# A change to a kernel

A Trainium2 kernel in raw Bass. Each change is traced through the code before it is run; then its result is given, and at the end why.

## The inputs

From the reference program:

~~~python
kernel_name = 'mk_decoder_postln_d2_seqx_r4_1a5188'
~~~

The reference program's inputs, by name, type and shape:

~~~text
x: float32 [8, 256, 256]
ctx_1024: float32 [8, 256, 256]
fside_BxSxS2_0: float32 [8, 256, 256]
mask_Bx1xSxS2_ik1: int32 [8, 1, 256, 256]
mask_Bx1xSxS2_bk0: bool [8, 1, 256, 256]
L0_attn_Wz: float32 [4, 256, 64]
L0_attn_bz: float32 [4, 64]
L0_attn_Wh: float32 [4, 256, 64]
L0_attn_bh: float32 [4, 64]
L0_attn_Wg: float32 [256, 256]
L0_attn_bg: float32 [256]
L0_xattn_Wq: float32 [256, 256]
L0_xattn_bq: float32 [256]
L0_xattn_Wk: float32 [256, 256]
L0_xattn_bk: float32 [256]
L0_xattn_Wv: float32 [256, 256]
L0_xattn_bv: float32 [256]
L0_xattn_Wo: float32 [256, 256]
L0_xattn_bo: float32 [256]
L0_ffn_weight: float32 [256, 256]
L0_ffn_gamma: float32 [256]
L0_ffn_beta: float32 [256]
L1_attn_Wq: float32 [256, 256]
L1_attn_bq: float32 [256]
L1_attn_Wk: float32 [256, 256]
L1_attn_bk: float32 [256]
L1_attn_Wv: float32 [256, 256]
L1_attn_bv: float32 [256]
L1_attn_Wo: float32 [256, 256]
L1_attn_bo: float32 [256]
L1_attn_rel_k: float32 [41, 16]
L1_attn_rel_v: float32 [41, 16]
L1_xattn_Wk: float32 [256, 256]
L1_xattn_bk: float32 [256]
L1_xattn_Wq: float32 [256, 256]
L1_xattn_bq: float32 [256]
L1_xattn_Wv: float32 [256, 256]
L1_xattn_bv: float32 [256]
L1_xattn_Wo: float32 [256, 256]
L1_xattn_bo: float32 [256]
L1_ffn_w_gate: int32 [768, 256]
L1_ffn_w_up: int32 [768, 256]
L1_ffn_w_down: int32 [256, 768]
~~~

## The kernel

This version passes the check below. Parts that the changes do not touch are left out, as marked.

~~~python
from contextlib import ExitStack
import concourse.bass as bass
import numpy as np
from concourse import mybir
F32 = mybir.dt.float32
BF16 = mybir.dt.bfloat16
I32 = mybir.dt.int32
U8 = mybir.dt.uint8
ALU = mybir.AluOpType
ACT = mybir.ActivationFunctionType
AX = mybir.AxisListType
RMAX = bass.bass_isa.ReduceOp.max
RADD = bass.bass_isa.ReduceOp.add
P = 128
B, S, D = 8, 256, 256
H, DH = 16, 16
HID = 768
FT = D // P
TT = S // P
HT = HID // P
REL = 20
NREL = 2 * REL + 1
EPS = 1e-5
# ... lines 24 to 40 left out
WMATS = ["Wz", "Wh", "Wg", "x0_Wq", "x0_Wk", "x0_Wv", "x0_Wo", "ffn", "sa_Wq", "sa_Wk", "sa_Wv",
         "sa_Wo", "x1_Wq", "x1_Wk", "x1_Wv", "x1_Wo"]
def ge(eng, sem, value):
    if isinstance(value, int) and value <= 0:
        return
    eng.wait_ge(sem, value)
def hold(eng, sem, value):
    if isinstance(value, int) and value <= 0:
        return
    eng.wait_ge(sem, value)
    eng.nop(nofuse=True)
class Steps:
    def __init__(self, eng, sem, batch, per):
        self.eng, self.sem, self.start, self.per, self.n = eng, sem, batch * per, per, 0
# ... lines 55 to 57 left out
    def wait(self):
        self.eng.wait_ge(self.sem, self.start + self.n)
    def hold(self):
        hold(self.eng, self.sem, self.start + self.n)
    def end(self):
        assert self.n == self.per, (self.n, self.per)
def rolled(eng, body):
    body(0, True, False)
    body(1, True, True)
    with eng.Fori(2, B) as b:
        body(b, True, True)
    body(B, False, True)
def decoder_kernel(nc, xT, ctxT, fside, mask0, mask1, wmats, cols_d, rows_d, gb, gate_up, down,
                   ident_d, rel_k_d, rel_v_d, mix_d, consts_d, out):
    ctx = ExitStack()
    with ctx:
        def sb(name, shape, dt=F32):
            return ctx.enter_context(nc.sbuf_tensor(name, shape, dt))
        def sem(name):
            return nc.alloc_semaphore(name)
        bank = [ctx.enter_context(nc.psum_tensor(f"bank{i}", [P, 512], F32)) for i in range(8)]
        x_feat = sb("x_feat", [P, FT, B * S])
        x_tok = sb("x_tok", [P, B, TT, D])
        c_feat = sb("c_feat", [P, FT, B * S])
        w_all_mats = sb("w_all_mats", [P, len(WMATS), FT, D])
        W = {n: w_all_mats[:, i, :, :] for i, n in enumerate(WMATS)}
# ... lines 84 to 87 left out
        neghalf = sb("neghalf", [P, TT])
        q_heads = sb("q_heads", [P, H // FT, FT, S])
        q_full = sb("q_full", [P, FT, S])
        q_par = sb("q_par", [P, 2, 2, FT, S])
        k_two = sb("k_two", [P, 2, FT, S])
        v_two = sb("v_two", [P, 2, TT, H, VW])
        Sx = sb("Sx", [P, 2, TT, S])
        Pr = sb("Pr", [P, 2, TT, S])
# ... lines 96 to 98 left out
        at = sb("at", [P, TT, D])
        aT = sb("aT", [P, FT, S])
        bias_rep = sb("bias_rep", [P, D])
        y_sb = sb("y_sb", [P, TT, D])
        st = sb("st", [P, TT, 6])
        mv = sb("mv", [P, TT, 2])
        ve = sb("ve", [P, TT])
        rstd = sb("rstd", [P, TT])
        xn = sb("xn", [P, TT, D])
# ... lines 108 to 124 left out
        def batch(t, b):
            return t[:, :, bass.ds(b * S, S)]
        def norm_begin(dve, sem_steps, b, y_ready, y_ready_at, y, with_residual, res_scale=None,
                       parts=(0, 1, 2)):
# ... lines 129 to 157 left out
        def norm_end(dve, rstd_ready, b, xn_ready, free_waits, y=y_sb):
# ... lines 159 to 165 left out
        def keep_batch(pool, b, stat, rstd_ready, xn_ready, kept, steps=4):
# ... lines 167 to 183 left out
        def project_rows(pe, dst, src, w, done):
            for t in range(TT):
                for k in range(FT):
                    last = pe.matmul(dst[:, t * D:(t + 1) * D], src[:, k, t * P:(t + 1) * P],
                                     w[:, k, :], start=(k == 0), stop=(k == FT - 1))
            last.then_inc(done, 1)
        def glu_weights():
            return (dist[:, 0, 0:6, :].rearrange("p h s -> p (h s)").rearrange("p (k n) -> p k n", k=FT),
                    dist[:, 0, 6:12, :].rearrange("p h s -> p (h s)").rearrange("p (k n) -> p k n", k=FT),
                    dist[:, 1, 0:6, :])
        dist = sb("dist", [P, TT, H, S])
        ones_w = sb("ones_w", [P, P])
        bnd = sb("bnd", [P, TT, H * NBAND])
        dist_pairs = dist[:, :, :, :].rearrange("p t h s -> p t (h s)")\
            .rearrange("p t (e s v) -> p t e s v", e=H // 2, v=2)
        rw = sb("rw", [P, TT, H // FT // 2, RW, 2])
# ... lines 200 to 204 left out
        mix = sb("mix", [P, 2 * P])
        rel_mix = xn[0:2 * NBAND, :, :].rearrange("p t f -> p (t f)")
        den = sb("den", [P, 2, TT, H])
        rl_wide = sb("rl_wide", [P, TT, D])
# ... lines 209 to 213 left out
        glu_in = sem("glu_in")
# ... lines 215 to 223 left out
        with nc.Block(no_gpsimd_drain=True) as block:
            @block.sync
            def _(sp):
                sp.dma_start(x_feat[:, :, 0:S], xT[:, 0:S].rearrange("(k p) n -> p k n", p=P))\
                    .then_inc(loaded_x0, 16)
                for i, n in enumerate(WMATS[:3]):
                    sp.dma_start(W[n][:, :, :], wmats[i].rearrange("(k p) n -> p k n", p=P))\
                        .then_inc(loaded_gru, 16)
            @block.scalar
            def _(act):
                act.dma_start(cols[:, :], cols_d).then_inc(loaded_small, 16)
                act.dma_start(rows[:, :], rows_d).then_inc(loaded_small, 16)
                act.dma_start(ident[:, :], ident_d).then_inc(loaded_small, 16)
            @block.vector
            def _(dve):
                dve.memset(ones[:, :], 1.0).then_inc(const_made, 1)
                dve.memset(neghalf[:, :], -0.5).then_inc(const_made, 1)
                dve.memset(ones_w[:, :], 1.0).then_inc(const_made, 1)
                dve.memset(dist[:, 1, :, :], 0.0).then_inc(zeros_made, 1)
# ... lines 243 to 250 left out
        with nc.Block(no_gpsimd_drain=True) as block:
# ... lines 252 to 380 left out
            def _(pool):
                pool.wait_ge(const_made, 3)
                with pool.Fori(0, B) as b:
                    keep_batch(pool, b, g_stat, g_rstd, g_xn, g_kept, 3)
# ... lines 385 to 404 left out
        f_st = sb("ffn_st", [P, TT, 6])
        f_mv = sb("ffn_mv", [P, TT, 2])
        f_ve = sb("ffn_ve", [P, TT])
        f_rstd_sb = sb("ffn_rstd", [P, TT])
# ... lines 409 to 417 left out
        FF_EARLY = 3
# ... lines 419 to 432 left out
        def keep_context(act, i):
# ... lines 434 to 440 left out
            else:
                for m in range(FT):
                    last = act.activation(batch(c_feat, i - B)[:, m, :], context_bank(i)[:, m * S:(m + 1) * S],
                                          ACT.Identity, bias=col(f"x1_bk{m}"), scale=1.0)
            last.then_inc(kv_sb, 1)
# ... lines 446 to 550 stand in the diff
            s_ = lambda n: sem(f"{name}_{n}")
            q_mm, k_mm, v_mm, s_mm, t_mm, pv_mm, back_mm, at_mm, y_mm = (
                s_(n + "_mm") for n in ("q", "k", "v", "s", "t", "pv", "back", "at", "y"))
            q_sb, k_sb, v_sb, at_sb, ot_sb = (
                s_(n + "_sb") for n in ("q", "k", "v", "at", "ot"))
            q_split, bv_wide, bias_mm, bias_sb, biased = (
                s_(n) for n in ("q_split", "bv_wide", "bias_mm", "bias_sb", "biased"))
            pt_dve, pt_act = s_("pt_even_sb"), s_("pt_odd_sb")
            s_max, p_exp = s_("s_max"), s_("p_exp")
            n_steps, normed, y_steps, rstd_ready, kept = (
# ... lines 561 to 570 left out
            def head(j, g):
# ... lines 572 to 622 left out
                    def turn_back(t, tt):
                        for j in range(NQ):
                            last = pe.transpose(m_bank[:, j * P:(j + 1) * P],
                                                OTq[:, j, tt * P:(tt + 1) * P], ident[:, :])
                        last.then_inc(back_mm, 1)
# ... lines 628 to 735 left out
                    def exps(n, g):
                        for t in range(TT):
                            act.wait_ge(s_max, TT * (4 * n + g) + t + 1)
                            last = act.activation(rows_of(g, t), rows_of(g, t), ACT.Exp,
                                                  bias=mq[:, g, t:t + 1], scale=-1.0)
                        last.then_inc(p_exp, 1)
                    def turned(n, g):
                        act.wait_ge(t_mm, 4 * n + g + 1)
                        ge(act, pv_mm, n - 1)
                        act.activation(PTq[:, 4 * (n % 2) + g, :, :],
                                       t_bank[g % 2][:, :].rearrange("p (k q) -> p k q", k=TT),
                                       ACT.Copy).then_inc(pt_act, 1)
                    def copy_ot(n):
                        b, j = divmod(n, NQ)
                        act.wait_ge(pv_mm, n + 1)
                        ge(act, back_mm, TT * b)
                        act.activation(OTq[:, j, :], o_bank[:, 0:S], ACT.Copy).then_inc(ot_sb, 1)
# ... lines 753 to 759 left out
                    def turn_at(b):
                        act.wait_ge(at_mm, b + 1)
                        ge(act, y_mm, b)
                        act.activation(aT[:, :, :], m_bank[:, :].rearrange("p (f t) -> p f t", f=FT),
                                       ACT.Copy).then_inc(at_sb, 1)
# ... lines 765 to 1104 left out
        def attention_mask():
            name = "x1"
            wq, wo = (W[f"{name}_W{c}"] for c in "qo")
            s_ = lambda n: sem(f"{name}_{n}")
            q_mm, s_mm, t_mm, pv_mm, back_mm, at_mm, y_mm, xt_mm = (
                s_(n + "_mm") for n in ("q", "s", "t", "pv", "back", "at", "y", "xt"))
            q_sb, at_sb, xt_sb, ot_sb = (s_(n + "_sb") for n in ("q", "at", "xt", "ot"))
            v_in = [s_(f"v_in{i}") for i in range(2)]
            q_split, bv_wide, bias_mm, bias_sb, biased = (
                s_(n) for n in ("q_split", "bv_wide", "bias_mm", "bias_sb", "biased"))
            pt_dve, pt_act = s_("pt_even_sb"), s_("pt_odd_sb")
            s_max, p_exp = s_("s_max"), s_("p_exp")
# ... lines 1117 to 1122 stand in the diff
            PTq = q_heads
            OTq = w_all_mats[:, 0:2, :, :].rearrange("p i k n -> p (i k) n")
            rows_of = [Sx[:, :, :, :].rearrange("p a t k -> p (a t) k"),
                       Pr[:, :, :, :].rearrange("p a t k -> p (a t) k")]
            def head(j, g):
# ... lines 1128 to 1130 left out
            with nc.Block(no_gpsimd_drain=True) as block:
                @block.tensor
                def _(pe):
                    def scores(n):
# ... lines 1135 to 1155 left out
                    def weigh(n):
# ... lines 1157 to 1172 left out
                    def turn_back(t, tt):
                        for j in range(NQ):
# ... lines 1175 to 1233 stand in the diff
                            project_rows(pe, m_bank, aT, wo, y_mm)
                    def fourth_round(b, n):
                        turn(n, 0)
# ... lines 1237 to 1242 stand in the diff
                    pe.wait_ge(prep, 1)
                    project_q(0)
# ... lines 1245 to 1247 left out
                    pe.matmul(o_bank[:, 0:D], ones[:, :], row(f"{name}_bo"), start=False, stop=True)\
                        .then_inc(bias_mm, 1)
# ... lines 1250 to 1261 stand in the diff
                        for t in range(TT):
                            act.wait_ge(s_max, TT * (4 * n + g) + t + 1)
# ... lines 1264 to 1266 left out
                    def turned(n, g):
                        act.wait_ge(t_mm, 4 * n + g + 1)
                        ge(act, pv_mm, n - 1)
                        act.activation(PTq[:, 4 * (n % 2) + g, :, :],
                                       t_bank[g % 2][:, :].rearrange("p (k q) -> p k q", k=TT),
                                       ACT.Copy).then_inc(pt_act, 1)
                    def copy_ot(n):
                        b, j = divmod(n, NQ)
                        act.wait_ge(pv_mm, n + 1)
                        ge(act, back_mm, TT * b)
                        act.activation(OTq[:, j, :], o_bank[:, 0:S], ACT.Copy).then_inc(ot_sb, 1)
# ... lines 1278 to 1284 left out
                    def turn_x(b):
                        act.wait_ge(xt_mm, b + 1)
                        act.activation(batch(x_feat, b), m_bank[:, :].rearrange("p (f t) -> p f t", f=FT),
                                       ACT.Copy).then_inc(xt_sb, 1)
                    def turn_at(b):
                        act.wait_ge(at_mm, b + 1)
                        ge(act, y_mm, b)
                        act.activation(aT[:, :, :], m_bank[:, :].rearrange("p (f t) -> p f t", f=FT),
                                       ACT.Copy).then_inc(at_sb, 1)
                    act.wait_ge(prep, 1)
                    copy_q(0)
# ... lines 1296 to 1322 stand in the diff
                        b, j = divmod(n, NQ)
                        if j == 0 and g == 0:
# ... lines 1325 to 1328 left out
                        for t in range(TT):
                            dve.tensor_tensor_reduce(
                                out=rows_of(g, t), in0=s_bank[g][:, t * S:(t + 1) * S],
                                in1=bias_two[:, b % 2, t, :], scale=-1.0, scalar=3e38, op0=ALU.add,
                                op1=ALU.min, accum_out=mq[:, g, t:t + 1]).then_inc(s_max, 1)
                    def turned(n, g):
# ... lines 1335 to 1339 left out
                    def normalise(t, tt):
# ... lines 1341 to 1354 left out
                        last.then_inc(normed, 1)
                    qc = cols[:, COLS.index(f"{name}_bq0"):COLS.index(f"{name}_bq0") + 2]
                    dve.tensor_scalar(qb[:, 0:2], qc, INV_SCALE, None, ALU.mult).then_inc(prep, 1)
                    for m in range(FT):
# ... lines 1359 to 1391 stand in the diff
                        ge(pool, s_max, TT * H * (b - 1))
                        pool.wait_ge(mask_in, 16 * (b + 1))
# ... lines 1394 to 1401 left out
                    def add_biases(b):
# ... lines 1403 to 1406 left out
                        last.then_inc(biased, 1)
                    def normalise(t):
                        pool.wait_ge(y_steps, 4 * (t + 1))
# ... lines 1410 to 1412 left out
                        for i in range(TT):
# ... lines 1414 to 1431 stand in the diff
                        ge(sp, pv_mm, NQ * (b - 1))
# ... lines 1433 to 1442 left out
                    for i, w_ in enumerate((g, u)):
                        sp.dma_start(w_.bitcast(I32), gate_up[i].rearrange("(k p) n -> p k n", p=P))\
                            .then_inc(glu_in, 16)
                    sp.dma_start(d.bitcast(I32), down.rearrange("(k p) n -> p k n", p=P))\
                        .then_inc(glu_in, 16)
# ... lines 1448 to 1454 stand in the diff
            q_mm, k_mm, v_mm, s_mm, t_mm, pv_mm, u_mm, rt_mm, y_mm, xt_mm, r_mm, bt_mm = (
                s_(n + "_mm") for n in ("q", "k", "v", "s", "t", "pv", "u", "rt", "y", "xt", "r", "bt"))
            q_sb, k_sb, v_sb, rt_sb, xt_sb, ot_sb, r_sb, bt_sb = (
                s_(n + "_sb") for n in ("q", "k", "v", "rt", "xt", "ot", "r", "bt"))
            q_split, bv_wide, bias_mm, bias_sb, biased, prep = (
                s_(n) for n in ("q_split", "bv_wide", "bias_mm", "bias_sb", "biased", "prep"))
            pt_dve, pt_act = s_("pt_even_sb"), s_("pt_odd_sb")
            s_max, p_exp = s_("s_max"), s_("p_exp")
            inverted, normed, y_steps, rstd_ready, kept = (
# ... lines 1464 to 1476 left out
            OTr = w_all_mats[:, 0:2, :, :].rearrange("p i k n -> p (i k) n")
# ... lines 1478 to 1509 left out
            with nc.Block(no_gpsimd_drain=True) as block:
                @block.tensor
                def _(pe):
# ... lines 1513 to 1597 left out
                    def mix_heads(b, m):
# ... lines 1599 to 1612 stand in the diff
                            scores(n + 1)
                        if 1 <= b < B - 2:
                            if b >= 2:
                                pe.wait_ge(y_steps, 4 * (b - 2) + 1)
# ... lines 1617 to 1842 left out
                    def turn_x(b):
                        act.wait_ge(xt_mm, b + 1)
                        act.activation(batch(x_feat, b), m_bank[:, :].rearrange("p (f t) -> p f t", f=FT),
                                       ACT.Copy).then_inc(xt_sb, 1)
# ... lines 1847 to 2247 left out
        def sublayer(run, *args):
            mark = nc.snapshot_sems()
            run(*args)
            nc.clear_and_free_semaphores(nc.allocated_since(mark))
# ... lines 2252 to 2259 stand in the diff
def lay_out(x, ctx_1024, fside_BxSxS2_0, mask_Bx1xSxS2_ik1, mask_Bx1xSxS2_bk0, w):
    def mat(a):
# ... lines 2262 to 2284 left out
    mix = np.zeros((2, P, 2 * P), np.float32)
# ... lines 2286 to 2300 left out
    block = np.where(q >= REL - 1, (q - REL + 1) // (NPART + 1), 0)
# ... lines 2302 to 2319 left out
def kernel(x, ctx_1024, fside_BxSxS2_0, mask_Bx1xSxS2_ik1, mask_Bx1xSxS2_bk0, **w):
# ... lines 2321 to 2326 left out
    for name in _INS:
        a = np.ascontiguousarray(data[name])
        arrays[f"in_{name}"] = a
        args.append(nc.dram_tensor(f"in_{name}", a.shape, mybir.dt.from_np(a.dtype),
                                   kind="ExternalInput").ap())
    args.append(nc.dram_tensor("out_x", (B, S, D), F32, kind="ExternalOutput").ap())
# ... lines 2333 to 2335 left out
~~~

## The check

Each version is built for the chip and then run in the instruction-level simulator with its race detector on. The run must end, and the outputs must be finite and agree with the reference within bounds. A version can fail by a data race, a semaphore race, a deadlock, NaN or inf, wrong values, a read of memory that it has not written, or a refusal by the build. The simulator fills memory that was never written with NaN and refuses most reads of bytes that still belong to an earlier tile.

## Change 1, to the kernel above

~~~diff
--- before.py
+++ after.py
@@ -446,105 +446,6 @@
         def store_values(sp, b):
             sp.wait_ge(kv_sb, b + 1)
             sp.dma_start(values[b], v_stage[:, TT * (b % 4):TT * (b % 4 + 1), :, :]).then_inc(v_stored[b % 4], 16)
-        def swiglu():
-            s_ = lambda n: sem(f"glu_{n}")
-            g_mm, u_mm, th_sb, prod, h_sb, y_mm, n_steps, rstd2, xn_ready, stored, w_dq = (
-                s_(n) for n in ("gate_mm", "up_mm", "tanh", "product", "hidden", "y_mm", "n_steps", "rstd2",
-                                "xn", "stored", "w_dequant"))
-            wg, wu, wd = glu_weights()
-            tanh = [Sx[:, 0, :, :], Sx[:, 1, :, :]]
-            gt = [Pr[:, 0, :, 0:S], Pr[:, 1, :, 0:S]]
-            hid = dist[:, 1, 6:12, :]
-            PAIRS = HT // 2
-            g_banks, u_banks = bank[0:PAIRS], bank[5:5 + PAIRS]
-            with nc.Block(no_gpsimd_drain=True) as block:
-                @block.tensor
-                def _(pe):
-                    pe.wait_ge(w_dq, 3)
-                    def body(b, head, tail):
-                        if head:
-                            for j in range(PAIRS):
-                                for w_, banks, done, free in ((wg, g_banks, g_mm, prod),
-                                                              (wu, u_banks, u_mm, h_sb)):
-                                    ge(pe, free, PAIRS * (b - 1) + j + 1)
-                                    dst = banks[j]
-                                    for i in range(2):
-                                        for k in range(FT):
-                                            m = 2 * j + i
-                                            last = pe.matmul(dst[:, i * S:(i + 1) * S],
-                                                             w_[:, k, m * P:(m + 1) * P],
-                                                             x_feat[:, k, bass.ds(b * S, S)],
-                                                             start=(k == 0), stop=(k == FT - 1))
-                                    last.then_inc(done, 1)
-                                if j == 0 and tail:
-                                    down_product(b - 1)
-                        elif tail:
-                            down_product(b - 1)
-                    def down_product(t):
-                        pe.wait_ge(h_sb, PAIRS * (t + 1))
-                        ge(pe, n_steps, 4 * t - 3)
-                        for tt in range(TT):
-                            for k in range(HT):
-                                last = pe.matmul(bank[4][:, tt * D:(tt + 1) * D],
-                                                 hid[:, k, tt * P:(tt + 1) * P], wd[:, k, :],
-                                                 start=(k == 0), stop=(k == HT - 1))
-                        last.then_inc(y_mm, 1)
-                    rolled(pe, body)
-                @block.scalar
-                def _(act):
-                    def body(b):
-                        for j in range(PAIRS):
-                            n = PAIRS * b + j
-                            act.wait_ge(g_mm, n + 1)
-                            ge(act, prod, n if j == 0 else n - 1)
-                            act.activation(tanh[j % 2], g_banks[j][:, :].rearrange("p (i t) -> p i t", i=2),
-                                           ACT.Tanh, scale=0.5).then_inc(th_sb, 1)
-                    body(0)
-                    with act.Fori(1, B) as b:
-                        body(b)
-                @block.vector
-                def _(dve):
-                    def norm(t):
-                        norm_begin(dve, n_steps, t, y_mm, t + 1, bank[4], True)
-                        norm_end(dve, rstd2, t, xn_ready, [(stored, 16 * t)])
-                    for w_ in (wg, wu, wd):
-                        dve.tensor_scalar(w_, w_.bitcast(I32), 1.0 / 127.0, None, ALU.mult).then_inc(w_dq, 1)
-                    def body(b, head, tail):
-                        if head:
-                            for j in range(PAIRS):
-                                n = PAIRS * b + j
-                                dve.wait_ge(th_sb, n + 1)
-                                ge(dve, h_sb, n if j == 0 else n - 1)
-                                dve.scalar_tensor_tensor(
-                                    out=gt[j % 2], in0=tanh[j % 2], scalar=1.0,
-                                    in1=g_banks[j][:, :].rearrange("p (i t) -> p i t", i=2),
-                                    op0=ALU.add, op1=ALU.mult).then_inc(prod, 1)
-                                dve.wait_ge(prod, n + 1)
-                                dve.wait_ge(u_mm, n + 1)
-                                if j == 0:
-                                    ge(dve, y_mm, b)
-                                dve.scalar_tensor_tensor(
-                                    out=hid[:, 2 * j:2 * j + 2, :], in0=gt[j % 2], scalar=0.5,
-                                    in1=u_banks[j][:, :].rearrange("p (i t) -> p i t", i=2),
-                                    op0=ALU.mult, op1=ALU.mult).then_inc(h_sb, 1)
-                                if j == 0 and tail:
-                                    norm(b - 1)
-                        elif tail:
-                            norm(b - 1)
-                    rolled(dve, body)
-                @block.gpsimd
-                def _(pool):
-                    with pool.Fori(0, B) as b:
-                        pool.wait_ge(n_steps, 4 * b + 4)
-                        pool.tensor_tensor(rstd[:, :], ve[:, :], neghalf[:, :], ALU.pow)\
-                            .then_inc(rstd2, 1)
-                @block.sync
-                def _(sp):
-                    with sp.Fori(0, B) as b:
-                        hold(sp, xn_ready, b + 1)
-                        sp.dma_start(out[b].rearrange("(t p) f -> p t f", p=P), xn[:, :, :])\
-                            .then_inc(stored, 16)
-                    hold(sp, stored, 16 * B)
         def attention_bias():
             name = "x0"
             wq, wk, wv, wo = (W[f"{name}_W{c}"] for c in "qkvo")
@@ -1117,6 +1018,43 @@
             n_steps, normed, y_steps, rstd_ready, kept = (
                 s_(n) for n in ("norm_steps", "normed", "y_steps", "rstd", "kept"))
             bias_made, mask_in, prep = (s_(n) for n in ("bias_made", "mask_in", "prep"))
+            x_steps, w_cast, g_mm, u_mm, th_sb, prod, h_made, hi_sb, r_made, mid_sb, lo_made = (
+                sem(f"glu_{n}") for n in ("x_steps", "w_cast", "gate_mm", "up_mm", "tanh", "product", "hidden",
+                                          "high", "rest", "middle", "low"))
+            d_mm, n_steps2, rstd2, xn_ready = (sem(f"glu_{n}") for n in ("down_mm", "n_steps", "rstd", "xn"))
+            stored = [sem(f"glu_stored{i}") for i in range(2)]
+            ints = glu_weights()
+            w_cells = rw[:, :, :, :, :].rearrange("p t e w v -> p (t e w v)")[:, 0:3 * FT * HID // 2].bitcast(BF16)
+            w_gate, w_up, w_down = (w_cells[:, i * FT * HID:(i + 1) * FT * HID] for i in range(3))
+            w_gate, w_up = (w.rearrange("p (k n) -> p k n", k=FT) for w in (w_gate, w_up))
+            w_down = w_down.rearrange("p (k n) -> p k n", k=HT)
+            def cells(area, pattern):
+                return area.rearrange(pattern).bitcast(BF16)
+            x_parts = [cells(a, "p h s -> p (h s)").rearrange("p (k n) -> p k n", k=FT)
+                       for a in (dist[:, 1, H // 2:H, :], dist[:, 0, 0:H // 2, :], dist[:, 0, H // 2:H, :])]
+            PAIR = 2 * S
+            h_high = cells(w_all_mats[:, 2:8, :, :], "p i k n -> p (i k n)").rearrange("p (a m t) -> p a m t", a=2, m=HT)
+            h_mid = c_feat[:, :, :].rearrange("p k n -> p (k n)")[:, 0:HT * PAIR].bitcast(BF16)\
+                .rearrange("p (a m t) -> p a m t", a=2, m=HT)
+            h_low = [cells(dist[:, 1, 0:HT, :], "p h s -> p (h s)").rearrange("p (m t) -> p m t", m=HT),
+                     bnd[:, :, :].rearrange("p t w -> p (t w)")[:, 0:HT * S].bitcast(BF16)
+                     .rearrange("p (m t) -> p m t", m=HT)]
+            th_two = [k_two[:, i, :, :].rearrange("p k n -> p (k n)") for i in range(2)]
+            gt_two = [q_par[:, 0, i, :, :].rearrange("p k n -> p (k n)") for i in range(2)]
+            hid_two = [q_par[:, 1, i, :, :].rearrange("p k n -> p (k n)") for i in range(2)]
+            y_two, xn_two = (y_sb, at), (xn, rl_wide)
+            st_two, mv_two, ve_two, rstd_two = (st, f_st), (mv, f_mv), (ve, f_ve), (rstd, f_rstd_sb)
+            NG = B // 2 * HT
+            UNIT = 1.0 / 127.0
+            def part_of(part, n, lo, hi):
+                p, m = divmod(n, HT)
+                if part == 2:
+                    return h_low[p % 2][:, m, lo:hi]
+                return (h_high, h_mid)[part][:, p % 2, m, lo:hi]
+            def down_bank(t, tt):
+                if t < B - 2:
+                    return bank[4 + t % 4][:, tt * D:(tt + 1) * D]
+                return bank[((6, 7), (4, 5))[t % 2][tt]][:, 0:D]
             NQ = H // 4
             HP = H // FT
             s_bank, t_bank, o_bank, m_bank = bank[0:4], bank[4:6], bank[6], bank[7]
@@ -1175,59 +1113,82 @@
                             last = pe.transpose(m_bank[:, j * P:(j + 1) * P],
                                                 OTq[:, j, tt * P:(tt + 1) * P], ident[:, :])
                         last.then_inc(back_mm, 1)
+                    def gate_up(n):
+                        p, m = divmod(n, HT)
+                        if n == 0:
+                            pe.wait_ge(w_cast, 3)
+                            pe.wait_ge(s_max, TT * H * B)
+                        if m == 0:
+                            pe.wait_ge(x_steps, 4 * 2 * (p + 1))
+                        for w_, dst, done, free in ((w_gate, bank[2 * (n % 2)], g_mm, prod),
+                                                    (w_up, bank[2 * (n % 2) + 1], u_mm, h_made)):
+                            ge(pe, free, n - 1)
+                            for k in range(FT):
+                                for i in range(3):
+                                    last = pe.matmul(dst[:, :], w_[:, k, m * P:(m + 1) * P],
+                                                     x_parts[i][:, k, p * PAIR:(p + 1) * PAIR],
+                                                     start=(k == 0 and i == 0), stop=(k == FT - 1 and i == 2))
+                            last.then_inc(done, 1)
+                    def down_steps(t, tt, ks):
+                        p, lo = t // 2, t % 2 * S + tt * P
+                        for k in ks:
+                            for i in range(3):
+                                last = pe.matmul(down_bank(t, tt), part_of(i, HT * p + k, lo, lo + P), w_down[:, k, :],
+                                                 start=(k == 0 and i == 0), stop=(k == HT - 1 and i == 2))
+                        return last
+                    def down(t):
+                        pe.wait_ge(lo_made, HT * (t // 2 + 1))
+                        ge(pe, n_steps2, 4 * (t - 4) + 1)
+                        if t == 3:
+                            pe.wait_ge(xt_sb, B)
+                        for tt in range(TT):
+                            last = down_steps(t, tt, range(HT))
+                        last.then_inc(d_mm, 1)
                     def first_round(b, n):
-                        if b < B:
-                            turn(n, 0)
-                            turn(n, 1)
-                            scores(n + 1)
-                            turn(n, 2)
-                            turn(n, 3)
-                        if 1 <= b <= B:
+                        turn(n, 0)
+                        turn(n, 1)
+                        scores(n + 1)
+                        turn(n, 2)
+                        turn(n, 3)
+                        if b >= 1:
                             weigh(n - 1)
                     def second_round(b, n):
-                        if b < B:
-                            turn(n, 0)
+                        turn(n, 0)
                         if b >= 2:
                             pe.wait_ge(kept, b - 1)
                             transpose_tiles(pe, m_bank, x_tok[:, b - 2, :, :], xt_mm)
-                        if b < B:
-                            turn(n, 1)
-                            scores(n + 1)
-                            turn(n, 2)
-                            turn(n, 3)
-                        if 1 <= b <= B:
+                        turn(n, 1)
+                        scores(n + 1)
+                        turn(n, 2)
+                        turn(n, 3)
+                        if b >= 1:
                             if b >= 2:
                                 pe.wait_ge(xt_sb, b - 1)
                             else:
                                 pe.wait_ge(q_sb, 3)
                             pe.wait_ge(ot_sb, NQ * b)
                             turn_back(b - 1, 0)
-                        if b < B:
-                            weigh(n - 1)
+                        weigh(n - 1)
                     def third_round(b, n):
-                        if b < B:
-                            turn(n, 0)
-                        if 1 <= b <= B:
+                        turn(n, 0)
+                        if b >= 1:
                             pe.wait_ge(normed, TT * (b - 1) + 1)
                             turn_back(b - 1, 1)
-                        if b < B:
-                            turn(n, 1)
-                            scores(n + 1)
-                        if 1 <= b <= B:
+                        turn(n, 1)
+                        scores(n + 1)
+                        if b >= 1:
                             pe.wait_ge(normed, TT * b)
                             transpose_tiles(pe, m_bank, at, at_mm)
-                        if b < B:
-                            turn(n, 2)
-                            turn(n, 3)
+                        turn(n, 2)
+                        turn(n, 3)
                         if b < B - 2:
                             if b >= 1:
                                 pe.wait_ge(at_sb, b)
                             else:
                                 pe.wait_ge(q_sb, 2)
                             project_q(b + 2)
-                        if b < B:
-                            weigh(n - 1)
-                        if 1 <= b <= B:
+                        weigh(n - 1)
+                        if b >= 1:
                             pe.wait_ge(at_sb, b)
                             if b < B - 2:
                                 pe.wait_ge(q_sb, b + 3)
@@ -1237,6 +1198,8 @@
                         turn(n, 1)
                         if b < B - 1:
                             scores(n + 1)
+                        else:
+                            gate_up(0)
                         turn(n, 2)
                         turn(n, 3)
                         weigh(n - 1)
@@ -1250,12 +1213,48 @@
                     pe.wait_ge(q_sb, 1)
                     project_q(1)
                     scores(0)
-                    for b in range(B + 2):
+                    for b in range(B):
                         first_round(b, NQ * b)
                         second_round(b, NQ * b + 1)
                         third_round(b, NQ * b + 2)
-                        if b < B:
-                            fourth_round(b, NQ * b + 3)
+                        fourth_round(b, NQ * b + 3)
+                    weigh(NQ * B - 1)
+                    gate_up(1)
+                    pe.wait_ge(kept, B - 1)
+                    pe.wait_ge(y_steps, 4 * (B - 2) + 1)
+                    transpose_tiles(pe, m_bank, x_tok[:, B - 2, :, :], xt_mm)
+                    pe.wait_ge(xt_sb, B - 1)
+                    pe.wait_ge(ot_sb, NQ * B)
+                    turn_back(B - 1, 0)
+                    gate_up(2)
+                    pe.wait_ge(normed, TT * (B - 1) + 1)
+                    turn_back(B - 1, 1)
+                    gate_up(3)
+                    pe.wait_ge(normed, TT * B)
+                    transpose_tiles(pe, m_bank, at, at_mm)
+                    gate_up(4)
+                    pe.wait_ge(at_sb, B)
+                    project_rows(pe, m_bank, aT, wo, y_mm)
+                    gate_up(5)
+                    gate_up(6)
+                    pe.wait_ge(kept, B)
+                    transpose_tiles(pe, m_bank, x_tok[:, B - 1, :, :], xt_mm)
+                    for n in range(HT + 1, NG):
+                        gate_up(n)
+                        if n % HT == 2:
+                            down(2 * (n // HT) - 2)
+                        if n % HT == 3:
+                            down(2 * (n // HT) - 1)
+                    pe.wait_ge(lo_made, NG - 1)
+                    pe.wait_ge(n_steps2, 4 * (B - 3) + 1)
+                    for t in (B - 2, B - 1):
+                        for tt in range(TT):
+                            down_steps(t, tt, range(HT - 1))
+                    pe.wait_ge(lo_made, NG)
+                    for t in (B - 2, B - 1):
+                        for tt in range(TT):
+                            last = down_steps(t, tt, (HT - 1,))
+                        last.then_inc(d_mm, 1)
                 @block.scalar
                 def _(act):
                     def exps(n, g):
@@ -1296,27 +1295,55 @@
                     act.wait_ge(bias_mm, 1)
                     act.activation(bias_rep[:, :], o_bank[:, 0:D], ACT.Copy).then_inc(bias_sb, 1)
                     copy_q(1)
-                    for b in range(B + 2):
+                    for b in range(B):
                         for j in range(NQ):
                             n = NQ * b + j
-                            if 1 <= n <= NQ * B:
+                            if n >= 1:
                                 turned(n - 1, 2)
-                            if b < B:
-                                exps(n, 0)
-                                exps(n, 1)
+                            exps(n, 0)
+                            exps(n, 1)
                             if j == 3 and b < B - 2:
                                 copy_q(b + 2)
-                            if 1 <= n <= NQ * B:
+                            if n >= 1:
                                 turned(n - 1, 3)
-                            if b < B:
-                                exps(n, 2)
-                                exps(n, 3)
+                            exps(n, 2)
+                            exps(n, 3)
                             if j == 1 and b >= 2:
                                 turn_x(b - 2)
-                            if 2 <= n <= NQ * B + 1:
+                            if n >= 2:
                                 copy_ot(n - 2)
-                            if j == 2 and 1 <= b <= B:
+                            if j == 2 and b >= 1:
                                 turn_at(b - 1)
+                    def tanh(n):
+                        act.wait_ge(g_mm, n + 1)
+                        ge(act, prod, n - 1)
+                        act.activation(th_two[n % 2], bank[2 * (n % 2)][:, :], ACT.Tanh, scale=0.5 * UNIT)\
+                            .then_inc(th_sb, 1)
+                    def high(n):
+                        act.wait_ge(h_made, n + 1)
+                        ge(act, d_mm, 2 * (n // HT - 1))
+                        act.activation(part_of(0, n, 0, PAIR), hid_two[n % 2], ACT.Copy).then_inc(hi_sb, 1)
+                    def middle(n):
+                        act.wait_ge(r_made, n + 1)
+                        act.activation(part_of(1, n, 0, PAIR), hid_two[n % 2], ACT.Copy).then_inc(mid_sb, 1)
+                    turned(NQ * B - 1, 2)
+                    turned(NQ * B - 1, 3)
+                    copy_ot(NQ * B - 2)
+                    tanh(0)
+                    copy_ot(NQ * B - 1)
+                    high(0)
+                    tanh(1)
+                    turn_x(B - 2)
+                    for n in range(2, NG + 2):
+                        middle(n - 2)
+                        if n <= NG:
+                            high(n - 1)
+                        if n == 5:
+                            turn_at(B - 1)
+                        if n < NG:
+                            tanh(n)
+                        if n == HT + 1:
+                            turn_x(B - 1)
                 @block.vector
                 def _(dve):
                     def peaks(n, g):
@@ -1359,33 +1386,97 @@
                         wide = dve.tensor_scalar(aT[:, m, 0:P], ones_w[:, 0:P], col(f"{name}_bv{m}"),
                                                  None, ALU.mult)
                     wide.then_inc(bv_wide, 1)
-                    for b in range(B + 2):
+                    for b in range(B):
                         for j in range(NQ):
                             n = NQ * b + j
-                            if b < B:
-                                peaks(n, 0)
-                                peaks(n, 1)
-                            if j == 2 and 1 <= b <= B:
+                            peaks(n, 0)
+                            peaks(n, 1)
+                            if j == 2 and b >= 1:
                                 normalise(b - 1, 0)
-                            if b < B:
-                                peaks(n, 2)
+                            peaks(n, 2)
                             if j == 0 and b >= 2:
                                 norm_begin(dve, y_steps, b - 2, y_mm, b - 1, m_bank, True, parts=(1,))
-                            if b < B:
-                                peaks(n, 3)
+                            peaks(n, 3)
                             if j == 0 and b >= 2:
                                 norm_begin(dve, y_steps, b - 2, y_mm, b - 1, m_bank, True, parts=(2,))
-                            if j == 2 and 1 <= b <= B:
+                            if j == 2 and b >= 1:
                                 normalise(b - 1, 1)
-                            if b < B:
-                                turned(n, 0)
-                            if j == 3 and 1 <= b <= B:
+                            turned(n, 0)
+                            if j == 3 and b >= 1:
                                 dve.wait_ge(biased, b)
                                 ge(dve, kept, b - 1)
                                 norm_begin(dve, y_steps, b - 1, y_mm, b, m_bank, True, parts=(0,))
-                            if b < B:
-                                turned(n, 1)
-                    dve.wait_ge(kept, B)
+                            turned(n, 1)
+                    def hidden(n):
+                        dve.wait_ge(th_sb, n + 1)
+                        ge(dve, h_made, n - 1)
+                        dve.scalar_tensor_tensor(out=gt_two[n % 2], in0=th_two[n % 2], scalar=1.0,
+                                                 in1=bank[2 * (n % 2)][:, :], op0=ALU.add, op1=ALU.mult)\
+                            .then_inc(prod, 1)
+                        dve.wait_ge(prod, n + 1)
+                        dve.wait_ge(u_mm, n + 1)
+                        ge(dve, lo_made, n - 1)
+                        dve.scalar_tensor_tensor(out=hid_two[n % 2], in0=gt_two[n % 2], scalar=0.5 * UNIT * UNIT,
+                                                 in1=bank[2 * (n % 2) + 1][:, :], op0=ALU.mult, op1=ALU.mult)\
+                            .then_inc(h_made, 1)
+                    def out_begin(t):
+                        step = Steps(dve, n_steps2, t, 4)
+                        i = t % 2
+                        dve.wait_ge(d_mm, t + 1)
+                        ge(dve, xn_ready, t - 1)
+                        if t < B - 2:
+                            step(dve.scalar_tensor_tensor(
+                                out=y_two[i][:, :, :], in0=bank[4 + t % 4][:, :].rearrange("p (t f) -> p t f", t=TT),
+                                scalar=UNIT, in1=x_tok[:, t, :, :], op0=ALU.mult, op1=ALU.add))
+                        else:
+                            for tt in range(TT):
+                                last = dve.scalar_tensor_tensor(out=y_two[i][:, tt, :], in0=down_bank(t, tt), scalar=UNIT,
+                                                                in1=x_tok[:, t, tt, :], op0=ALU.mult, op1=ALU.add)
+                            step(last)
+                        step.wait()
+                        for tt in range(TT):
+                            last = dve.bn_stats(st_two[i][:, tt, :], y_two[i][:, tt, :])
+                        step(last)
+                        step.hold()
+                        for tt in range(TT):
+                            last = dve.bn_aggr(mv_two[i][:, tt, :], st_two[i][:, tt, :])
+                        step(last)
+                        step.wait()
+                        step(dve.tensor_scalar(ve_two[i][:, :], mv_two[i][:, :, 1], EPS, None, ALU.add))
+                        step.end()
+                    def out_end(t):
+                        i = t % 2
+                        dve.wait_ge(rstd2, t + 1)
+                        ge(dve, stored[i], 16 * (t // 2))
+                        for tt in range(TT):
+                            last = dve.tensor_scalar(xn_two[i][:, tt, :], y_two[i][:, tt, :], mv_two[i][:, tt, 0:1],
+                                                     rstd_two[i][:, tt:tt + 1], ALU.subtract, ALU.mult)
+                        last.then_inc(xn_ready, 1)
+                    norm_begin(dve, y_steps, B - 2, y_mm, B - 1, m_bank, True, parts=(1, 2))
+                    hidden(0)
+                    hidden(1)
+                    normalise(B - 1, 0)
+                    hidden(2)
+                    normalise(B - 1, 1)
+                    hidden(3)
+                    hidden(4)
+                    dve.wait_ge(biased, B)
+                    dve.wait_ge(kept, B - 1)
+                    norm_begin(dve, y_steps, B - 1, y_mm, B, m_bank, True)
+                    for n in range(5, NG):
+                        hidden(n)
+                        t = 2 * (n // HT) - 2
+                        if n >= HT and n % HT == 3:
+                            out_begin(t)
+                        if n >= HT and n % HT == 4:
+                            out_end(t)
+                            out_begin(t + 1)
+                        if n >= HT and n % HT == 5:
+                            out_end(t + 1)
+                    out_begin(B - 2)
+                    out_begin(B - 1)
+                    out_end(B - 2)
+                    out_end(B - 1)
                 @block.gpsimd
                 def _(pool):
                     def make_bias(b):
@@ -1414,18 +1505,70 @@
                             last = pool.tensor_scalar(x_tok[:, t, i, :], y_sb[:, i, :], mv[:, i, 0:1],
                                                       rstd[:, i:i + 1], ALU.subtract, ALU.mult)
                         last.then_inc(kept, 1)
+                    def cast_weights():
+                        pool.wait_ge(glu_in, 16 * 3)
+                        for w_, raw in zip((w_gate, w_up, w_down), ints):
+                            pool.tensor_copy(w_, raw.bitcast(I32)).then_inc(w_cast, 1)
+                    def split_x(b):
+                        step = Steps(pool, x_steps, b, 4)
+                        whole = batch(x_feat, b)
+                        high, mid, low = (batch(part, b) for part in x_parts)
+                        pool.wait_ge(xt_sb, b + 1)
+                        pool.wait_ge(w_cast, 3)
+                        step(pool.tensor_copy(high, whole))
+                        step.wait()
+                        step(pool.tensor_tensor(whole, whole, high, ALU.subtract))
+                        step.wait()
+                        step(pool.tensor_copy(mid, whole))
+                        step.wait()
+                        step(pool.tensor_tensor(low, whole, mid, ALU.subtract))
+                        step.end()
+                    def rest(n):
+                        pool.wait_ge(hi_sb, n + 1)
+                        pool.tensor_tensor(hid_two[n % 2], hid_two[n % 2], part_of(0, n, 0, PAIR), ALU.subtract)\
+                            .then_inc(r_made, 1)
+                    def low(n):
+                        pool.wait_ge(mid_sb, n + 1)
+                        ge(pool, d_mm, 2 * (n // HT - 1))
+                        pool.tensor_tensor(part_of(2, n, 0, PAIR), hid_two[n % 2], part_of(1, n, 0, PAIR), ALU.subtract)\
+                            .then_inc(lo_made, 1)
+                    def out_inverse(t):
+                        pool.wait_ge(n_steps2, 4 * (t + 1))
+                        pool.tensor_tensor(rstd_two[t % 2][:, :], ve_two[t % 2][:, :], neghalf[:, :], ALU.pow)\
+                            .then_inc(rstd2, 1)
                     make_bias(0)
                     split_q(0)
                     split_q(1)
-                    for b in range(B + 2):
+                    for b in range(B):
                         if b < B - 1:
                             make_bias(b + 1)
                         if b >= 2:
                             normalise(b - 2)
-                        if b < B:
-                            add_biases(b)
+                        add_biases(b)
+                        if b == 1:
+                            cast_weights()
+                        if b >= 2:
+                            split_x(b - 2)
                         if b < B - 2:
                             split_q(b + 2)
+                    normalise(B - 2)
+                    rest(0)
+                    split_x(B - 2)
+                    for n in range(1, NG + 1):
+                        if n < NG:
+                            rest(n)
+                        low(n - 1)
+                        if n == 4:
+                            normalise(B - 1)
+                        if n == HT + 1:
+                            split_x(B - 1)
+                        t = 2 * (n // HT) - 2
+                        if HT <= n < NG and n % HT == 4:
+                            out_inverse(t)
+                        if HT <= n < NG and n % HT == 5:
+                            out_inverse(t + 1)
+                    out_inverse(B - 2)
+                    out_inverse(B - 1)
                 @block.sync
                 def _(sp):
                     def load_values(b):
@@ -1448,7 +1591,12 @@
                     for b in range(2, B):
                         load_mask(b)
                         load_values(b)
-                    sp.wait_ge(glu_in, 16 * 3)
+                    for t in range(B):
+                        sp.wait_ge(xn_ready, t + 1)
+                        sp.dma_start(out[t].rearrange("(t p) f -> p t f", p=P), xn_two[t % 2][:, :, :])\
+                            .then_inc(stored[t % 2], 16)
+                    for i in range(2):
+                        sp.wait_ge(stored[i], 16 * (B // 2))
         def attention_relative():
             wq, wk, wv, wo = (W[f"sa_W{c}"] for c in "qkvo")
             s_ = lambda n: sem(f"sa_{n}")
@@ -1599,14 +1747,15 @@
                         pe.wait_ge(ot_sb, NQ * b + 2 * (m + 1))
                         pe.wait_ge(bt_sb, NQ * b + 2 * (m + 1))
                         for e in range(2):
+                            pe.matmul(m_bank[:, 0:S], mix[:, e * P:(e + 1) * P], OTr[:, 2 * m + e, :],
+                                      start=(e == 0), stop=False)
+                        for e in range(2):
                             j = 2 * m + e
-                            pe.matmul(m_bank[:, 0:S], mix[:, e * P:(e + 1) * P], OTr[:, j, :],
-                                      start=(e == 0), stop=False)
                             for u in range(2):
-                                i = 2 * e + u
-                                last = pe.matmul(m_bank[:, 0:S], rel_mix[:, i * P:(i + 1) * P],
+                                c = (2 * e + u) * P + P // 2 * u
+                                last = pe.matmul(m_bank[P // 2 * u:P // 2 * (u + 1), 0:S], rel_mix[:, c:c + P // 2],
                                                  bT[0:2 * NBAND, 4 * j + TT * u:4 * j + TT * (u + 1), :],
-                                                 start=False, stop=(i == 3))
+                                                 start=False, stop=(e == 1))
                         last.then_inc(u_mm, 1)
                     def first_round(b, n):
                         if b < B:
@@ -2252,8 +2401,7 @@
             nc.all_engine_barrier()
         sublayer(attention_bias)
         sublayer(attention_relative)
-        sublayer(attention_mask)
-        swiglu()
+        attention_mask()
     return nc
 _INS = ["xT", "ctxT", "fside", "mask0", "mask1", "wmats", "cols", "rows", "gb", "gate_up", "down",
         "ident", "rel_k", "rel_v", "mix", "consts"]
~~~

### Trace

1. Hunks in order.
- `swiglu` is removed with its block and semaphores.
- `attention_mask` gains 17 `glu_*` semaphores and views: `w_cells` over `rw`; `x_parts` over `dist`; `h_high` over `w_all_mats[:, 2:8]`; `h_mid` over `c_feat`; `h_low` over `dist[:, 1, 0:6]` and `bnd`; `th_two` over `k_two`; gt/hid over `q_par`; `at`, `rl_wide`, `f_*` as second buffers.
- PE: rounds lose their `b >= B` branches; `gate_up`, `down` and an explicit tail use banks 0-7.
- ACT: `tanh`, `high`, `middle`. DVE: `hidden`, `out_begin`, `out_end`. Pool: `cast_weights`, `split_x`, `rest`, `low`, `out_inverse`. SP: output stores.
- `mix_heads` writes 64-partition halves. The final calls drop `sublayer` and `swiglu`.

2. Shapes, with HT=6, NG=24, PAIR=512. Each part in `x_parts` is 8*256 fp32 = 4096 bf16 = FT*2048. `h_high` is 6*2*256 = 3072 fp32 = 6144 bf16 = 2*6*512. `h_mid` takes 3072 of the 4096 fp32 in `c_feat`. `h_low[0]` is 1536 fp32 = 3072 bf16 = 6*512. `w_cells` needs 2304 fp32 from 16*RW, so RW >= 144; `bnd` needs 1536 from 32*NBAND, so NBAND >= 48. The values of RW and NBAND stand in lines left out; 2*NBAND is a partition count, so NBAND <= 64. No new buffer is allocated.

3. Do the views overlap live data? The int weights lie in dist[0,0:12] and dist[1,0:6]. The x parts lie in dist[1,8:16], dist[0,0:8], dist[0,8:16]. `split_x` has `pool.wait_ge(w_cast, 3)`, which covers the raw reads, and `h_low[0]` is written later still. `OTq` is matrices 0:2, x1 weights are 12:16, so 2:8 is disjoint from both. `c_feat` holds the x1 keys; `middle(0)` follows `gate_up(0)`, which has `pe.wait_ge(s_max, TT * H * B)` = 256, so every score is finished. The same chain covers `k_two` and `q_par`. Where `bias_two` and the mask staging lie is left out.

4. Operand legality. The matmuls are bf16 by bf16 into fp32, with moving width 512 (gate) or 256 (down), inside one bank. Pool touches only SBUF. Each `scalar_tensor_tensor` has one PSUM input, within the VectorE limit of one PSUM tensor input that the Trainium skill's PSUM page states. Integer weights of int8 size are exact in bf16, and x and hidden go in three bf16 parts, about 24 bits. Scales: tanh(0.5*UNIT*g), then (1+tanh)*g*0.5*UNIT*UNIT*u, then down times UNIT: correct.

5. PE banks. `gate_up(n)` uses banks 2*(n%2) and +1. For n=0 and n=1 the free waits are skipped, and s_max 256 covers banks 0-3. For n=2, prod >= 1 and h_made >= 1 mean hidden(0) has read banks 0 and 1; tanh(0) precedes through th_sb. For n=23, 22 is waited: hidden(21) is done. Sound.

6. `down(t)`: t=0..3 use banks 4..7. Banks 4 and 5 were copied by `turned` before the last weigh, bank 6 by copy_ot(31) (`ot_sb, NQ * B`), and bank 7 has `if t == 3: pe.wait_ge(xt_sb, B)`. t=4 and t=5 wait n_steps2 1 and 5, the reads of t=0 and t=1. At the end n_steps2 >= 21 means out_begin(5) has read; t=6 uses banks 6,7 and t=7 banks 4,5. Are interleaved accumulations harmful? For t=6,7 the k 0..4 part leaves four groups open, but each has its own bank, so no start clears another's bits. In `down`, tt=0 is finished before tt=1 starts in the same bank.

7. Hand-over from the loop, where removed rounds carried waits. PE: weigh(31), gate_up(1), kept 7. Pool normalise(6) needs y_steps 28; DVE part 0 ran at b=7, j=3, and `parts=(1, 2)` runs before hidden(0). Then x_tok[6] goes to bank 7, xt_mm 7, ACT turn_x(6) after tanh(1). tanh(1) sits after high(0), which needs h_made 1; hidden(0) needs only gate_up(0) and tanh(0). No cycle. turn_back(7,0) waits xt_sb 7 and ot_sb 32; copy_ot(31) precedes high(0).

8. Middle of the tail. hidden(2) needs lo_made 1: low(0) follows rest(1), which needs hi_sb 2, high(1) at ACT n=2, then tanh(2) comes after. hidden(1) precedes all this on DVE. hidden(4) needs lo_made 3: low(2) at Pool n=3, middle(2) at ACT n=4 before tanh(4). Then DVE waits y_mm 8: PE projects after gate_up(4) and at_sb 8; turn_at(7) at ACT n=5 follows high(4), needing h_made 5, which is already posted. Pool normalise(7) at n=4 then gets y_steps 32. PE kept 8 follows gate_up(6), which needs prod 5 and x_steps 16, both there. split_x(7) at Pool n=7 needs turn_x(7) at ACT n=7, after tanh(7); gate_up(7) needs prod 6, hidden(5). Closed.

9. Steady trip. down(0) after gate_up(8) needs lo_made 6: middle(5) at ACT n=7. DVE out_begin(0) after hidden(9); out_end(0) after hidden(10) needs rstd2 1; out_inverse(0) at Pool n=10 follows rest(10), whose high(10) needs only hidden(10), and low(9), whose middle(9) precedes high(10). out_inverse(1) at n=11 is alike with hidden(11). gate_up(18) needs x_steps 32 = 8 batches of 4. Slot reuse: high(12) waits d_mm 2, high(18) waits 4; middle(12) follows high(12) on ACT; low waits d_mm itself. Does a semaphore come up short? d_mm ends at 8, xn_ready 8, each `stored` 64, matching `16 * (B // 2)`.

10. Second buffers. y_sb is reused by out_begin(0) after d_mm 1, behind PE's kept 8. out_begin(t+2) waits xn_ready t+1, so out_end(t) has finished with y, mv and rstd. xn is protected by `ge(dve, stored[i], 16 * (t // 2))`, one semaphore per buffer. The in-place subtract on `x_feat` comes after turn_x(b), which itself follows project_q(b); nothing printed outside `split_x` reads that batch later. In `rest`, hid_two is rewritten after hi_sb, and hidden(n) waits lo_made n-1.

11. `mix_heads`: both `mix` matmuls now come first over 128 partitions, starting at e=0; then halves 64u..64u+63. c reaches 3*128+64 = 448, plus 64 = 512, the width of `rel_mix`. The bits of all quadrants are set by then, so start=False adds. Does the dropped half hold zeros? A head order of 8m+2g+e puts u in half u; `head` is left out, though the q_par parity layout fits that order. No printed line contradicts it.

12. Semaphores without `sublayer` are not cleared, and nothing reuses them. The riskiest new access is `h_mid` on the keys in `c_feat`, closed by `pe.wait_ge(s_max, TT * H * B)`. Remaining doubt lies in NBAND, RW, `bias_two` and the zero pattern of `rel_mix`, with the build or wrong values as the likelier failures. No fault is found in the printed lines; a pass is forecast.

Verdict before the run: it passes the check (chance of passing: 77 in 100).

### Result

The version passed the check.

## Why change 1 passed

A near version failed with a semaphore race:

~~~text
SemaphoreRace: DVE (I-14449) waits for semaphore $197 glu_stored >= 16, which can be met by SP (I-14935) (incremented it to 16) and also by SP (I-14937) (incremented it to 32): on hardware the wait may pass after either.
~~~

From that version to this one:

~~~diff
--- before.py
+++ after.py
@@ -1022,6 +1022,6 @@
                 sem(f"glu_{n}") for n in ("x_steps", "w_cast", "gate_mm", "up_mm", "tanh", "product", "hidden",
                                           "high", "rest", "middle", "low"))
-            d_mm, n_steps2, rstd2, xn_ready, stored = (
-                sem(f"glu_{n}") for n in ("down_mm", "n_steps", "rstd", "xn", "stored"))
+            d_mm, n_steps2, rstd2, xn_ready = (sem(f"glu_{n}") for n in ("down_mm", "n_steps", "rstd", "xn"))
+            stored = [sem(f"glu_stored{i}") for i in range(2)]
             ints = glu_weights()
             w_cells = rw[:, :, :, :, :].rearrange("p t e w v -> p (t e w v)")[:, 0:3 * FT * HID // 2].bitcast(BF16)
@@ -1448,5 +1448,5 @@
                         i = t % 2
                         dve.wait_ge(rstd2, t + 1)
-                        ge(dve, stored, 16 * (t - 1))
+                        ge(dve, stored[i], 16 * (t // 2))
                         for tt in range(TT):
                             last = dve.tensor_scalar(xn_two[i][:, tt, :], y_two[i][:, tt, :], mv_two[i][:, tt, 0:1],
@@ -1595,6 +1595,7 @@
                         sp.wait_ge(xn_ready, t + 1)
                         sp.dma_start(out[t].rearrange("(t p) f -> p t f", p=P), xn_two[t % 2][:, :, :])\
-                            .then_inc(stored, 16)
-                    sp.wait_ge(stored, 16 * B)
+                            .then_inc(stored[t % 2], 16)
+                    for i in range(2):
+                        sp.wait_ge(stored[i], 16 * (B // 2))
         def attention_relative():
             wq, wk, wv, wo = (W[f"sa_W{c}"] for c in "qkvo")
~~~

The new tail writes two output buffers in turn, `y_two, xn_two = (y_sb, at), (xn, rl_wide)`, and two stores can be in flight together: SP issues the store of t as soon as `sp.wait_ge(xn_ready, t + 1)` opens, without waiting for the store of t-1. `out_end(t)` must know that the store of t-2 has landed before it rewrites `xn_two[i]`.

The near version kept one `stored` semaphore and waited `ge(dve, stored, 16 * (t - 1))`. At t=2 that is 16, while the stores of t=0 and t=1 may both be in flight. Its message names this shape: DVE waits for `glu_stored >= 16`, which the SP increment to 16 or the one to 32 can meet. That the wait is the t=2 one is likely from the value.

This version has one semaphore per buffer, `.then_inc(stored[t % 2], 16)`, and `ge(dve, stored[i], 16 * (t // 2))`. At t=2 it waits 16 on `stored[0]`, which only the t=0 store can have raised, because the t=2 store needs `xn_ready` 3, posted by that same `out_end`. The DMA page of the Trainium skill states the rule: one semaphore per in-flight slot, since completions of two DMAs can fill one count. The other hand-overs hold by counts such as `pe.wait_ge(s_max, TT * H * B)`.

On a chip. No chip run of this version is shown, and a pass in the simulator leaves that open.

The trace in hindsight. The forecast was right. Step 10 holds the deciding line, "one semaphore per buffer", and step 9 recounts 64 for each final wait; the trace did not name the race that a shared semaphore causes, and ranked the `c_feat` reuse as riskiest.

Step 2's bounds, RW at least 144 and NBAND at least 48, recount correctly.

Step 1's "gains 17 `glu_*` semaphores" recounts too: eleven, four and two `stored` make 17.

Steps 2, 3 and 11 rested on left-out lines: NBAND, RW, `bias_two`, `head` and the zero pattern of `rel_mix`; step 11's head order was a guess. The result settles that the views fit and the half-height `mix_heads` products agree within the bounds.

To carry over. When a single output buffer with one store in flight becomes two buffers with overlapping stores, check that each increment that a wait does not count is ordered after that wait or after the increments that it counts; a completion semaphore for each buffer is what gives that order here.
